# A change to a kernel

A Trainium2 kernel in raw Bass. Each change is traced through the code before it is run; then its result is given, and at the end why.

## The inputs

From the reference program:

~~~python
kernel_name = 'mk_gnn_resnorm_d2_gnn_r8_30dd6c'
~~~

The reference program's inputs, by name, type and shape:

~~~text
x: float32 [6250, 128]
src: int32 [106250]
dst: int32 [106250]
edge_attr_3: float32 [106250, 3]
edge_type_4: int32 [106250]
edge_weight: float32 [106250]
L0_gnn_W_up0: float32 [32, 32]
L0_gnn_W_up1: float32 [32, 32]
L0_gnn_mlp_w0: float32 [8, 64]
L0_gnn_mlp_b0: float32 [64]
L0_gnn_mlp_w1: float32 [64, 64]
L0_gnn_mlp_b1: float32 [64]
L0_gnn_mlp_w2: float32 [64, 128]
L0_gnn_mlp_b2: float32 [128]
L0_gnn_W_out0: float32 [64, 32]
L0_gnn_W_out1: float32 [64, 32]
L1_gnn_W1: float32 [4, 256, 128]
L1_gnn_b1: float32 [4, 128]
L1_gnn_W2: float32 [4, 128, 128]
L1_gnn_b2: float32 [4, 128]
L1_gnn_attn_w: float32 [4, 256]
L1_gnn_attn_b: float32 [4]
L1_gnn_w_ih: float32 [384, 128]
L1_gnn_w_hh: float32 [384, 128]
L1_gnn_b_ih: float32 [384]
L1_gnn_b_hh: float32 [384]
L1_gnn_ln_gamma: float32 [128]
L1_gnn_ln_beta: float32 [128]
~~~

## The kernel

This version passes the check below. Parts that the changes do not touch are left out, as marked.

~~~python
import concourse.bass as bass
from concourse import mybir
from concourse.alu_op_type import AluOpType as ALU
from contextlib import ExitStack
P = 128
N = 6250
E = 106250
H = 128
MUL = 32
NB = 8
T = 4
WIN = 32
# ... lines 13 to 20 left out
NT = -(-N // P)
NP = NT * P
NACC = NP + 16
NACC0 = NP + P
GRP = 7
NG = NT // GRP
PW = H + 1
HID = 64
ECH = 16
SPC = STEPS // (ECH // 2)
HALF = P * TPS // 2
LN_EPS = 1e-5
OUT_OF_RANGE = 1024.0
UN = 2 * P
UNITS = 23
LAST = UN * UNITS
BOUND = (NT - 1) * P
CH = 3
CHUNKS = -(-NT // CH)
AHEAD = CHUNKS - 3 * SLOTS
END = NT - UN * UNITS // P
# ... lines 42 to 57 left out
class Own:
    def __init__(self, eng, sem):
        self.eng, self.sem, self.n = eng, sem, 0
    def did(self, ins):
        self.n += 1
        ins.then_inc(self.sem, 1)
        return self.n
    def then(self, ins):
        self.eng.wait_ge(self.sem, self.did(ins))
# ... lines 67 to 77 left out
def build(nc, a, out):
    top = ExitStack()
    with top:
        m = Mem(nc, top)
        k = dict(
            acc=m.sb("acc", [P, T * NACC]),
# ... lines 84 to 91 left out
            part=m.sb("part", [P, 1]), one=m.sb("one", [P, 1]), minus_half=m.sb("minus_half", [P, 2]),
            gate=m.sem("gate"), last_st=m.sem("last_st"),
            idx1=m.sb("idx1", [P, SLOTS, TPS], u32), idx_in1=m.sems("idx_in1", SLOTS),
        )
        dram = dict(
            emb=nc.dram_tensor("emb_d", [2 * NB, (STEPS + 1) * HALF], f32).ap(),
            length=nc.dram_tensor("length_d", [3 * ECH, SPC * HALF], bf16).ap(),
# ... lines 99 to 104 left out
            p_tab=nc.dram_tensor("p_tab_d", [NP * T, PW], f32).ap(),
# ... lines 106 to 131 left out
def first_mlp(m):
    return dict(
        h1=m.sb("h1", [P, HALF]), h2=m.sb("h2", [P, HALF]),
        ps_h=m.ps("ps_h", [P, HALF]), ps_x=m.ps("ps_x", [P, 512]), ps_w=m.ps("ps_w", [P, 2, TPS, H]),
# ... lines 136 to 159 left out
def node_views(k, later):
    at = 2 * NACC0
    v = {}
    for name, n in (("sums", 2 * UN), ("x_in", UN), ("x1", UN), ("x1_t", UN), ("p_buf", 2 * T * PW), ("w_out", 2 * H), ("bias", T * PW // 2), ("bias_r", T * PW // 2),
                    ("x_in_e", END * P), ("x1_e", END * P), ("x1_te", END * P), ("p_buf_e", END * T * PW)):
        v[name] = k["acc"][:, at:at + n]
        at = at + n
# ... lines 167 to 170 left out
    for name in ("p_buf", "p_buf_e"):
# ... lines 172 to 175 left out
    early = v["p_buf_e"].rearrange("p b n -> p (b n)")[0:3, :]
# ... lines 177 to 186 left out
    for part, tab in enumerate((w["w_p"], w["w_q"])):
# ... lines 188 to 202 left out
def split3(e, own, src, hi, mid, lo, rest):
# ... lines 204 to 207 left out
    own.then(e.tensor_copy(lo, rest))
SPANS = [slice(lo * HALF, hi * HALF) for lo, hi in ((0, SPC // 2), (SPC // 2, SPC))]
def powers(k):
    return k["acc"][:, 2 * NACC0:2 * NACC0 + SPC * HALF]
def store_powers(e, dram, k, emb_st, n):
    span = SPANS[n]
    first, steps = span.start // HALF, (span.stop - span.start) // HALF
    for g in range(ECH // 2):
        at_step = SPC * g + first
        e.dma_start(dram["emb"][:, at_step * HALF:(at_step + steps) * HALF],
                    powers(k)[2 * NB * g:2 * NB * (g + 1), span]).then_inc(emb_st, 16)
def prepare(nc, a, k, dram, w, mlp):
    with ExitStack() as ctx:
        m = Mem(nc, ctx)
        acc = k["acc"]
        cols = SPC * HALF
        at = 2 * NACC0
        emb = powers(k)
        vec = acc[:, at + cols:at + cols + 3 * TILES].rearrange("p (t c) -> p t c", c=3)
        vec2 = acc[:, at + cols + 3 * TILES:at + cols + 6 * TILES].rearrange("p (t c) -> p t c", c=3)
# ... lines 228 to 239 left out
        cleared = keys + 4096
# ... lines 241 to 247 left out
        dst_r, type_r = (acc[0:rows, n * row:(n + 1) * row] for n in range(2))
        start_r = acc[0:rows, 2 * row:2 * row + PPS]
        key_r = acc[0:rows, KEY_AT:keys].bitcast(bf16)
# ... lines 251 to 257 left out
        x_t = [vec.rearrange("p t c -> p (t c)")[:, 0:XT], acc[:, 0:XT], acc[:, row:row + XT]]
        x_t += [w["gx"][:, u].rearrange("p t f -> p (t f)")[:, 0:XT] for u in range(SLOTS)]
        own_tab = m.sb("tab", [P, OWN_TABS, GRP, H])
        y_flat = w["y"][:].rearrange("p t c -> p (t c)")
        tab = [own_tab[:, g] for g in range(OWN_TABS)]
        tab += [y_flat[:, n * XT:(n + 1) * XT].rearrange("p (t f) -> p t f", f=H) for n in range(NG - OWN_TABS)]
        by_act, by_sync = (0, 2, 4), (1, 3, 5, 6)
        ps_m = mlp["ps_w"]
        ps_b = [mlp["ps_h"], mlp["ps_x"], m.ps("ps_b", [P, HALF])]
        early = SPANS[0].stop // HALF
        mlp_ok = m.sem("mlp_ok")
        def bank(s):
            return ps_b[s % BANKS if s < early else 1 + s % 2]
        of_row, of_i, of_at = (m.sb(n, [3 * ECH, c], dt) for n, c, dt in (
            ("of_row", P, bf16), ("of_i", 1, i32), ("of_at", 1, f32)))
        of_d, of_g = (free[0:3 * ECH, 3 * TILES - (n + 1) * P:3 * TILES - n * P] for n in range(2))
        ld_len, ld_dst, ld_type, ld_vec, ld_w, ld_up, ld_b2 = (m.sem(n) for n in (
            "ld_len", "ld_dst", "ld_type", "ld_vec", "ld_w", "ld_up", "ld_b2"))
        ld_x = m.sems("ld_x", NG)
        clear, gate = m.sem("clear"), k["gate"]
        v_own, s_own, g_own = (m.sem(n) for n in ("v_own", "s_own", "g_own"))
        len_ok, exp_ok, norm_ok, root_ok, idx_ok = (m.sem(n) for n in ("len_ok", "exp_ok", "norm_ok", "root_ok", "idx_ok"))
        stored, mm_ok, tab_ok = (m.sem(n) for n in ("stored", "mm_ok", "tab_ok"))
        tab_st, len_st = m.sem("tab_st"), m.sem("len_st")
        wide_mm, centre_ok = (m.sem(n) for n in ("wide_mm", "centre_ok"))
        def load_rows_t(e, g):
            e.dma_start(x_t[g], a["x_t"][:, g * XT:(g + 1) * XT]).then_inc(ld_x[g], 16)
        with nc.Block(no_gpsimd_drain=True) as block:
            @block.sync
            def _(e):
                e.dma_start(length, a["length"].rearrange("e (q n) -> (e q) n", q=WIDE)).then_inc(ld_len, 16)
                for g in by_sync:
                    load_rows_t(e, g)
                for u in range(SLOTS):
                    e.dma_start(w["idx"][:, u, :], a["src"].bitcast(u32)[:, u * TPS:(u + 1) * TPS])\
                        .then_inc(w["idx_in"][u], 16)
                for name in ("w0", "w1", "w2", "b0", "b1"):
                    e.dma_start(w[name][:], a["mlp_" + name]).then_inc(ld_w, 16)
                e.dma_start(b2f[:].rearrange("p t n -> p (t n)"), a["mlp_b2"].to_broadcast([3, 4 * P])).then_inc(ld_b2, 16)
                by_row = [dram["length"][ECH * r:ECH * (r + 1), :].rearrange("e (q n) -> (e q) n", q=WIDE) for r in range(3)]
                for r in range(3):
                    e.wait_ge(len_ok, r + 1)
# ... lines 300 to 308 stand in the diff
                e.dma_start(dst_r.bitcast(i32), a["dst_row"]).then_inc(ld_row, 16)
                e.dma_start(type_r.bitcast(i32), a["type_row"]).then_inc(ld_row, 16)
                e.dma_start(start_r.bitcast(i32), a["start"].rearrange("o (j q) -> (o j) q", q=PPS))\
                    .then_inc(ld_row, 16)
                e.wait_ge(clear, 1)
                e.dma_start(dram["emb"][:, STEPS * HALF:], k["zero"][0:2 * NB, :]).then_inc(stored, 16)
                e.wait_ge(exp_ok, 1)
                store_powers(e, dram, k, emb_st, 0)
                e.wait_ge(exp_ok, len(SPANS))
                e.wait_ge(stored, 16 * 3)
                e.wait_ge(ld_w, 16 * 5)
            @block.scalar
            def _(e):
                def node_rows(g):
                    e.wait_ge(mm_ok, g + 1)
                    e.activation(tab[g], ps_m[:, g % 2, 0:GRP, :], ACT.Copy, scale=float(MUL) ** -0.5)\
                        .then_inc(tab_ok, 1)
                def square(s):
                    if s == 0:
                        e.wait_ge(centre_ok, 1)
                    e.wait_ge(wide_mm, s + 1)
                    e.activation(emb[:, s * HALF:(s + 1) * HALF], bank(s)[:], ACT.Square, bias=centre[:],
                                 scale=float(NB - 1)).then_inc(s_own, 1)
                def power(n):
                    e.wait_ge(s_own, spans[n].stop // HALF)
                    e.activation(emb[:, spans[n]], emb[:, spans[n]], ACT.Exp, scale=-0.5).then_inc(exp_ok, 1)
                e.dma_start(w_up[:], a["w_up"]).then_inc(ld_up, 16)
                for g in by_act:
                    load_rows_t(e, g)
                def zero(lo, hi):
                    e.activation(acc[:, lo:hi], k["zero"][:, 0:1].to_broadcast([P, hi - lo]), ACT.Copy)
                e.preload_act_table(ACT.Exp)
                e.wait_ge(clear, 1)
                zero(keys, cleared)
                for g in range(NG):
                    node_rows(g)
                for s in range(early):
                    square(s)
                power(0)
                square(early)
                square(early + 1)
                e.preload_act_table(ACT.Silu)
                layer0_silu(e, w, mlp, 1, 1)
                square(early + 2)
                layer0_silu(e, w, mlp, 2, 1)
                square(early + 3)
                e.wait_ge(norm_ok, 1)
                e.activation(norm2[:], norm2[:], ACT.Sqrt, scale=1.0 / 3.0).then_inc(root_ok, 1)
                e.preload_act_table(ACT.Silu)
                layer0_silu(e, w, mlp, 1, 2)
                square(early + 4)
                layer0_silu(e, w, mlp, 2, 2)
                square(early + 5)
                square(early + 6)
                power(1)
                e.wait_ge(idx_ok, 1)
                e.dma_start(dram["p_idx"], p_idx).then_inc(stored, 16)
                e.dma_start(dram["q_idx"], q_idx).then_inc(stored, 16)
                e.wait_ge(row_ok, 1)
                e.dma_start(dram["key_row"], key_r).then_inc(row_st, 16)
            @block.gpsimd
            def _(e):
                own = Own(e, g_own)
                own.then(e.iota(centre_i[:], pattern=[[0, 1]], base=0, channel_multiplier=1))
                own.then(e.iota(k["iota"][:], pattern=[[1, P]], base=0, channel_multiplier=0,
                                allow_small_or_imprecise_dtypes=True))
                e.memset(k["zero"][:], 0.0).then_inc(clear, 1)
                own.then(e.iota(over_i[:], pattern=[[0, 1]], base=1, channel_multiplier=1))
                own.then(e.iota(over[:], pattern=[[UN, LTILES // (2 * SLOTS * PPS) + 1], [0, SLOTS * PPS]],
                                base=-2 * UN, channel_multiplier=0, allow_small_or_imprecise_dtypes=True))
                own.then(e.iota(hit[:, 0:LTILES // 2], pattern=[[CH * P, LTILES // (2 * PPS)], [0, PPS]],
                                base=CH * P - WIN, channel_multiplier=0, allow_small_or_imprecise_dtypes=True))
                own.then(e.iota(k["part"][:], pattern=[[0, 1]], base=0, channel_multiplier=1,
# ... lines 382 to 389 stand in the diff
                                         fill=1.0, base=0, pattern=[[-1, P]], channel_multiplier=1))
                for g in range(NG):
# ... lines 392 to 397 stand in the diff
                    e.wait_ge(w["idx_in"][u], 16)
                    e.sem_inc(gate, 1)
                    gather_step(e, w["idx"], dram["node0"], w["gx"], w["landed"], u)
            @block.vector
            def _(e):
                own = Own(e, v_own)
                e.wait_ge(g_own, 2)
                own.then(e.tensor_scalar(of_i[:], centre_i[0:3 * ECH, :], ECH - 1, None, ALU.bitwise_and))
                own.then(e.tensor_scalar(of_at[:], of_i[:], float(NB), None, ALU.mult))
                own.then(e.tensor_scalar(of_d, k["iota"][0:3 * ECH, :], of_at[:], None, ALU.subtract))
                own.then(e.tensor_scalar(of_g, of_d, 0.0, None, ALU.is_ge))
                own.then(e.scalar_tensor_tensor(of_row[:], of_d, float(NB), of_g, ALU.is_lt, ALU.mult))
                own.then(e.tensor_scalar(centre_i[:], centre_i[:], NB - 1, None, ALU.bitwise_and))
                e.tensor_scalar(centre[:], centre_i[:], -1.0, None, ALU.mult).then_inc(centre_ok, 1)
                e.wait_ge(ld_len, 16)
                own.then(e.tensor_scalar(norm2[:], length, 1.0, OUT_OF_RANGE, ALU.is_gt, ALU.mult))
                own.then(e.scalar_tensor_tensor(length, length, 0.0, norm2[:], ALU.max, ALU.add))
                for r, source in enumerate((length, norm2[:], norm2[:])):
                    if r > 0:
                        own.then(e.tensor_tensor(norm2[:], length if r == 1 else norm2[:], len_parts[r - 1], ALU.subtract))
                    own.then(e.tensor_copy(len_parts[r], source))
                    e.sem_inc(len_ok, 1)
                e.wait_ge(g_own, 6)
                own.then(e.tensor_scalar(over_i[:], over_i[:], P - SLOTS, None, ALU.bitwise_and))
                own.then(e.tensor_scalar(over_r[:], over_i[:], float(UN // SLOTS), -2.0 * UN, ALU.mult, ALU.add))
                own.then(e.tensor_scalar(over_r[:], over_r[:], float(BOUND), None, ALU.min))
                own.did(e.tensor_scalar(full_r[:], k["part"][:], float(CH * P), float(CH * P - WIN), ALU.mult, ALU.add))
                own.did(e.memset(k["one"][:], 1.0))
                own.did(e.memset(w["ones"][:], 1.0))
                e.wait_ge(ld_w, 16 * 5)
                own.did(e.tensor_scalar(w["w0"][:], w["w0"][:], float(NB) ** 0.5, None, ALU.mult))
                e.wait_ge(ld_b2, 16)
                b2_all = b2f[:].rearrange("p t n -> p (t n)")
                split3(e, own, b2_all, *(part[:] for part in b2_parts), b2_all)
                for r in range(3):
                    own.then(e.tensor_scalar(b2_of[:, r:r + 1], k["part"][0:3, :], float(r), None, ALU.is_equal))
                own.then(e.tensor_scalar(w["b2"][:], b2_parts[0][:], b2_of[:, 0:1], None, ALU.mult))
                for r in range(1, 3):
                    own.then(e.scalar_tensor_tensor(w["b2"][:], b2_parts[r][:], b2_of[:, r:r + 1], w["b2"][:],
                                                    ALU.mult, ALU.add))
                e.sem_inc(mlp_ok, 1)
                e.wait_ge(ld_dst, 16 * 2)
                own.did(e.tensor_copy(dstf[:], dst_i[:]))
                own.then(e.tensor_copy(startf[:], start_i))
                pairs = "p (g t) -> p g t"
                of_step = startf[:].rearrange("p (j q) -> p j q", q=PPS)[:, :, 0]
                own.then(e.scalar_tensor_tensor(startf[:], past, float(BOUND), startf[:], ALU.min, ALU.max))
                own.then(e.tensor_tensor(startf[:], startf[:], hit[:, 0:LTILES // 2], ALU.min))
                own.did(e.tensor_copy(k["start"][:], startf[0:1, :]))
                own.did(e.tensor_tensor(w["dloc"][:].rearrange(pairs, t=TPS), dstf[:].rearrange(pairs, t=TPS),
                                        spread(of_step, 2, TPS), ALU.subtract))
                own.then(e.tensor_tensor(k["dloc"][:].rearrange(pairs, t=2), dstf[:].rearrange(pairs, t=2),
                                         spread(startf[:], 2, 2), ALU.subtract))
                e.wait_ge(ld_vec, 16)
                e.wait_ge(len_st, 16 * 3)
                for some in quarters:
                    own.did(e.tensor_tensor(vec2[:, some], vec[:, some], vec[:, some], ALU.mult))
                e.wait_ge(v_own, own.n)
                e.tensor_reduce(norm2[:], vec2, AX.X, ALU.add).then_inc(norm_ok, 1)
                e.wait_ge(ld_type, 16 * 2)
                own.then(e.tensor_copy(k["typef"][:], type_i[:]))
                own.did(e.scalar_tensor_tensor(p_idx, src_i[:], float(T), k["typef"][:], ALU.mult, ALU.add))
                own.then(e.scalar_tensor_tensor(q_idx, dstf[:], float(T), k["typef"][:], ALU.mult, ALU.add))
                e.sem_inc(idx_ok, 1)
                e.wait_ge(tab_st, 16 * NG)
                e.wait_ge(root_ok, 1)
                own.then(e.tensor_scalar(norm2[:], norm2[:], 1e-12 / 3.0 ** 0.5, None, ALU.add))
                own.then(e.reciprocal(norm2[:], norm2[:]))
                for some in quarters:
                    own.did(e.tensor_tensor(w["y"][:, some], vec[:, some], spread(norm2[:, some], 2, 3), ALU.mult))
                e.wait_ge(ld_row, 16 * 3)
                own.then(e.tensor_scalar(start_r.bitcast(i32), start_r.bitcast(i32), over_r[0:rows, :], full_r[0:rows, :],
                                         ALU.max, ALU.min))
                by_pair = "p (q n) -> p q n"
                own.then(e.tensor_tensor(dst_r.rearrange(by_pair, q=PPS), dst_r.bitcast(i32).rearrange(by_pair, q=PPS),
                                         spread(start_r.bitcast(i32), 2, 2 * P), ALU.subtract))
                own.then(e.scalar_tensor_tensor(key_r, dst_r, float(T), type_r.bitcast(i32), ALU.mult, ALU.add))
                e.sem_inc(row_ok, 1)
                own.did(e.memset(acc[:, 0:KEY_AT], 0.0))
            @block.tensor
            def _(e):
                def node_rows(g):
                    e.wait_ge(ld_x[g], 16)
                    if g >= 2:
                        e.wait_ge(tab_ok, g - 1)
                    for t in range(GRP):
                        last = e.matmul(ps_m[:, g % 2, t, :], x_t[g][:, t * P:(t + 1) * P], w_up[:],
                                        start=True, stop=True)
                    last.then_inc(mm_ok, 1)
                def widen(s):
                    if s == 0:
                        e.wait_ge(ld_len, 16 * 2)
                    if s >= BANKS:
                        e.wait_ge(s_own, (s - BANKS if s < early else s - 2) + 1)
                    e.matmul(bank(s)[:], of_row[:], narrow[:, s * HALF:(s + 1) * HALF], start=True,
                             stop=True).then_inc(wide_mm, 1)
                e.wait_ge(clear, 1)
                for _ in range(WARM):
                    e.matmul(mlp["ps_x"][:], k["zero"][:, 0:P], k["zero"][:], start=True, stop=True)
                e.wait_ge(ld_up, 16)
                for g in range(NG):
                    node_rows(g)
                for s in range(early + 2):
                    widen(s)
                def first(j):
                    e.matmul(mlp["ps_h"][:], w["w0"][:], emb[0:2 * NB, j * HALF:(j + 1) * HALF], start=True, stop=True)\
                        .then_inc(mlp["h1_mm"], 1)
                e.wait_ge(mlp_ok, 1)
                e.wait_ge(tab_ok, NG)
                e.wait_ge(exp_ok, 1)
                first(0)
                widen(early + 2)
                layer0_second(e, w, mlp, 1)
                widen(early + 3)
                layer0_third(e, w, mlp, 0, 1)
                first(1)
                widen(early + 4)
                layer0_second(e, w, mlp, 2)
                widen(early + 5)
# ... lines 517 to 524 left out
def gather_step(e, idx, table, buf, landed, h, tiles=range(TPS)):
# ... lines 526 to 590 left out
def edges0(nc, a, k, dram, w, later, v, mlp, left):
    with ExitStack() as ctx:
        m = Mem(nc, ctx)
        idx, gx, idx_in, landed = (w[n] for n in ("idx", "gx", "idx_in", "landed"))
        emb = m.sb("emb0", [2 * NB, 2, HALF])
        msgs = [Messages(m, str(h)) for h in range(2)]
        hot = m.sb("hot0", [P, 2, TPS, P])
        stats, mv, rstd = m.sb("stats0", [P, END, 6]), m.sb("mv0", [P, END, 2]), m.sb("rstd0", [P, END])
# ... lines 599 to 605 left out
        used, half_ok, plain_ok, ws_ok, y_ok, own, sum_mm, acc_own = (
            m.sem(n) for n in ("used", "half_ok", "plain_ok", "ws_ok", "y_ok", "own0", "sum_mm", "acc_own"))
        later_ld, iota_ok, w_ok, w_own, sums_ok = (m.sem(n) for n in ("later_ld", "iota_ok", "w_ok", "w_own0",
                                                                                "sums_ok0"))
        o_mm, x_ld, x_used, own_x, var_ok, root_ok, x1_ok, t_mm, t_ok, p_mm, p_even, p_odd = (
            m.sem(n + "_0") for n in ("o_mm", "x_ld", "x_used", "own_x", "var_ok", "root_ok", "x1_ok",
                                      "t_mm", "t_ok", "p_mm", "p_even", "p_odd"))
        x1_st, xt_st, p_st, pad_st = (m.sem(n + "_0") for n in ("x1_st", "xt_st", "p_st", "pad_st"))
# ... lines 614 to 617 left out
        p_g = dram["p_tab"].rearrange("(t p y) f -> p t (y f)", p=P, y=T)
        acc = k["acc"][:, 0:2 * NACC0].rearrange("p (b n) -> p b n", b=2)
# ... lines 620 to 624 left out
        TWO, ONE = slice(0, END - 1), slice(END - 1, END)
        parts = slice(0, FIRST_PART), slice(FIRST_PART, FULL)
        with nc.Block(no_gpsimd_drain=True) as block:
            @block.sync
            def _(e):
                def load_idx(j, u):
                    e.dma_start(idx[:, u, :], src_v[:, bass.ds(j * TPS, TPS)]).then_inc(idx_in[u], 16)
                def load_emb(j, h):
                    e.wait_ge(h1_mm, j + 4)
                    e.dma_start(emb[:, h, :], dram["emb"][:, bass.ds(j * HALF + 5 * HALF, HALF)]).then_inc(emb_in[h], 16)
# ... lines 635 to 638 left out
                def store_tables(g):
                    e.wait_ge(p_even, g * 2 + 2)
                    e.sem_inc(gate_x, 1)
                    e.wait_ge(p_odd, g * 2 + 3)
                    e.sem_inc(gate_x, 1)
                    e.dma_start(p_g[:, bass.ds(g * UB, UB), :], v["p_buf"]).then_inc(p_st, 16)
# ... lines 645 to 652 left out
                def steps(i, unit, before, last=False, idx_from=0):
                    for u in range(SLOTS):
                        if not last and u >= idx_from:
                            e.wait_ge(landed[u], i * (16 * TPS) + 16 * TPS)
                            load_idx(i * SLOTS + (u + SLOTS), u)
                        if not last:
                            load_emb(i * SLOTS + u, 1 - u % 2)
                        if before and u == 1:
                            store_tables(i - (LAG + 1))
                        if unit and u == 2:
                            if not last:
                                load_x(i - (LAG - 1))
                            store_x1(i - LAG)
                        if unit and u == 3:
                            store_x1_t(i - LAG)
                def early_idx(u):
                    e.wait_ge(landed[u], 16 * TPS)
                    load_idx(SLOTS + u, u)
                for u in range(SLOTS - 2):
                    early_idx(u)
                store_powers(e, dram, k, mlp["emb_st"], 1)
                e.wait_ge(mlp["emb_st"], 16 * ECH)
                for h in range(2):
                    e.dma_start(emb[:, 1 - h, :], dram["emb"][:, (h + 3) * HALF:(h + 4) * HALF]).then_inc(emb_in[1 - h], 16)
                early_idx(SLOTS - 2)
                assert load_later(e, a, later, v, later_ld) == N_LATER
                e.dma_start(dram["x1_t"][:, NP:], k["zero"][:, 0:CHUNKS * CH * P - NP]).then_inc(pad_st, 16)
                e.sem_inc(x_used, 1)
                for s in (x1_st, xt_st, p_st):
                    e.sem_inc(s, 16)
                load_x(0)
                for u in range(SLOTS):
                    e.dma_start(k["idx1"][:, u, :], dram["p_idx"][:, u * TPS:(u + 1) * TPS]).then_inc(k["idx_in1"][u], 16)
                steps(0, False, False, idx_from=SLOTS - 1)
                with e.Fori(1, LAG) as i:
                    steps(i, False, False)
                steps(LAG, True, False)
                with e.Fori(LAG + 1, LOOPS - 1) as i:
                    steps(i, True, True)
# ... lines 692 to 718 stand in the diff
                e.wait_ge(idx_in[SLOTS - 1], 16)
                e.sem_inc(gate, 1)
                gather_step(e, idx, dram["node0"], gx, landed, SLOTS - 1)
                gather_loop(e, idx, idx_in, dram["node0"], gx, landed, used, gate, last_landed)
                left.run(e, "gpsimd", left.flag(e, "gpsimd"))
            @block.scalar
            def _(e):
                def components(j, h, tiles):
                    for t in tiles:
                        last = msgs[h].by_component(e, t, w["y"][:, bass.ds(j * TPS + t, 1), :]
                                                    .rearrange("p t c -> p (t c)"))
                    return last
                CLEAR = (T * NACC - v["end"]) // (LAG * SLOTS)
                assert CLEAR * LAG * SLOTS == T * NACC - v["end"]
                def clear_high(j):
                    e.wait_ge(mlp["emb_st"], 16 * ECH)
                    e.activation(k["acc"][:, bass.ds(j * CLEAR + v["end"], CLEAR)],
                                 k["zero"][:, 0:1].to_broadcast([P, CLEAR]), ACT.Copy)
                def copy_sums(g, added):
                    e.wait_ge(acc_own, added + 2)
                    e.wait_ge(o_mm, g + 1)
                    e.sem_inc(gate_x, 1)
                    e.activation(v["sums"], acc[:, :, bass.ds(g * UN, UN)], ACT.Copy).then_inc(sums_ok, 1)
                def clear_sums(g):
                    e.wait_ge(sums_ok, g + 1)
                    e.sem_inc(gate_x, 1)
                    e.activation(acc[:, :, bass.ds(g * UN, UN)], k["zero"][:].rearrange("p (b n) -> p b n", b=2),
                                 ACT.Copy)
                def root(value, tiles):
                    e.wait_ge(var_ok, value)
                    e.activation(rstd[:, tiles], rstd[:, tiles], ACT.Sqrt).then_inc(root_ok, 1)
                def nodes_t(g):
                    e.wait_ge(t_mm, g + 1)
                    e.wait_ge(xt_st, g * 16 + 16)
                    e.activation(v["x1_t"], ps_x[:, 0:UN], ACT.Copy).then_inc(t_ok, 1)
                def table_out(g, t, bank=ps_x[:]):
                    e.wait_ge(p_mm, g * 4 + (2 * t + 2))
                    if t == 0:
                        e.wait_ge(p_st, g * 16 + 16)
                    e.activation(v["p_buf"][:, t, HW:2 * HW], bank[:, 0:HW], ACT.Copy).then_inc(p_odd, 1)
# ... lines 759 to 795 left out
                def end_out(t):
                    e.wait_ge(p_mm, 4 * UNITS + 2 * t + 2)
                    e.activation(v["p_buf_e"][:, t, HW:2 * HW], ends[2 * t + 1][:, 0:HW], ACT.Copy).then_inc(p_odd, 1)
                table_out(UNITS - 1, 0, unit_bank[1])
                root(UNITS + 1, TWO)
                table_out(UNITS - 1, 1, unit_bank[3])
                end_copy(0, TWO)
                root(UNITS + 2, ONE)
                flag = left.flag(e, "scalar")
                end_out(0)
                end_copy(1, ONE)
# ... lines 807 to 810 left out
            def _(e):
# ... lines 812 to 828 left out
                def nodes_out(g):
                    e.wait_ge(sums_ok, g + 1)
                    e.wait_ge(p_odd, g * 2 + 1)
# ... lines 832 to 839 left out
                def table(g, t, b):
                    if b == 1:
                        e.wait_ge(p_even, g * 2 + (t + 1))
                    elif t == 1:
                        e.wait_ge(p_odd, g * 2 + 2)
# ... lines 845 to 847 left out
                def end_sums(added, part, tiles):
                    e.wait_ge(acc_own, added)
                    for t in range(tiles.start, tiles.stop):
                        last = node_sums(acc[:, :, LAST + t * P:LAST + (t + 1) * P], ps_a[:, 0, t - tiles.start, :])
# ... lines 852 to 898 left out
                e.sem_inc(p_odd, 1)
# ... lines 900 to 911 left out
                end_sums(STEPS + 1, 0, TWO)
# ... lines 913 to 920 left out
                e.wait_ge(p_even, 2 * UNITS - 1)
                end_turn(0, TWO)
                unit_half(3)
                end_sums(STEPS + 3, 1, ONE)
                e.wait_ge(t_ok, UNITS + 1)
                e.wait_ge(p_odd, 2 * UNITS)
                end_half(0)
                e.wait_ge(p_even, 2 * UNITS)
                end_half(1)
                e.wait_ge(p_odd, 2 * UNITS + 1)
                end_half(2)
                end_turn(1, ONE)
# ... lines 933 to 938 left out
            def _(e):
# ... lines 940 to 943 left out
                def add(j, h, part=0):
                    e.load([reg], k["start"][0:1, bass.ds(j * PPS, 1)])
                    at = acc[:, :, bass.ds(e.snap(reg, min_val=0, max_val=N), P)]
# ... lines 947 to 974 left out
                def table_out(g, t, bank=ps_x[:]):
# ... lines 976 to 978 left out
                    e.tensor_tensor(v["p_buf"][:, t, 0:HW], bank[:, 0:HW], v["bias_r"], ALU.add).then_inc(p_even, 1)
                def weights(own_w):
                    w_out, w_p, w_q = v["w_out"], later["w_p"], later["w_q"]
                    e.wait_ge(later_ld, 16 * N_LATER)
                    own_w.did(e.tensor_copy(v["bias_f"][:, :, H], later["att_b"][:]))
# ... lines 984 to 994 left out
                        own_w.then(e.tensor_scalar(row_of[:, r:r + 1], k["part"][0:3, :], float(r), None, ALU.is_equal))
# ... lines 996 to 1003 left out
                def hits():
                    own_w = Own(e, w_own)
                    own_w.did(e.scalar_tensor_tensor(k["key"][:], k["typef"][:], float(WIN), k["dloc"][:],
# ... lines 1007 to 1081 left out
                e.memset(k["acc"][:, KEY_AT:KEY_AT + TPS * P // 2], 0.0).then_inc(acc_own, 1)
# ... lines 1083 to 1100 left out
                residual(v["x1_e"][:, TWO, :], ps_a[:, 0, 0:END - 1, :], v["x_in_e"][:, TWO, :], (pad_st, 32), UNITS, TWO)
                add(STEPS - 1, 1)
                last_second(1)
                normalise(v["x1_e"], UNITS, TWO)
                table_out(UNITS - 1, 1, unit_bank[2])
                add(STEPS - 1, 1, 1)
                residual(v["x1_e"][:, ONE, :], ps_a[:, 0, 0:1, :], v["x_in_e"][:, ONE, :], (pad_st, 32), UNITS + 1, ONE)
                normalise(v["x1_e"], UNITS + 1, ONE)
                flag = left.flag(e, "vector")
                for t in range(END):
                    e.wait_ge(p_mm, 4 * UNITS + 2 * t + 1)
                    e.tensor_tensor(v["p_buf_e"][:, t, 0:HW], ends[2 * t][:, 0:HW], v["bias_r"], ALU.add)\
                        .then_inc(p_even, 1)
                left.run(e, "vector", flag)
class Turns:
    def __init__(self, turn, gate):
        self.turn, self.gate = turn, gate
    def length(self, plan):
        return sum(x[0] * self.length(x[1]) if isinstance(x[0], int) else 1 for x in plan)
    def emit(self, e, name, plan, done=0, index=()):
        for x in plan:
            if isinstance(x[0], int):
                count, body = x
                size = self.length(body)
                with e.Fori(0, count) as r:
                    self.emit(e, name, body, r * size + done, (*index, r))
                done = done + count * size
            else:
                who, work = x
                if who == name:
                    e.wait_ge(self.turn, done + 1)
                    e.sem_inc(self.gate, 1)
                    work(e, index).then_inc(self.turn, 1)
                done = done + 1
class Left:
    def __init__(self, k, m, layer, plan):
        self.k, self.layer, self.turns = k, layer, Turns(m.sem("turn"), m.sem("turn_gate"))
        self.plan = [(who, lambda e, _: e.nop()) for who in ("gpsimd", "scalar", "tensor", "vector")] + plan
    def flag(self, e, name):
        flag = e.alloc_register(f"left{self.layer}_{name}")
        e.load([flag], self.k["n_left"][0:1, self.layer:self.layer + 1])
        return flag
# ... lines 1143 to 1149 stand in the diff
    e.wait_ge(sem, value)
    e.sem_inc(turn_nop, 1)
    return e.nop()
def gather_all(e, idx, table, buf, sem):
    for t in range(TPS):
        e.indirect_dma_start(out=buf[:, t, :], out_offset=None, in_=table,
                             in_offset=bass.IndirectOffsetOnAxis(ap=idx[:, t:t + 1], axis=0)).then_inc(sem, 16)
def leftover0(nc, a, k, dram, w, v):
    with ExitStack() as ctx:
        m = Mem(nc, ctx)
        idx, emb = m.sb("idx_l", [P, TPS], u32), m.sb("emb_l", [2 * NB, HALF])
        gx, msgs = m.sb("gx_l", [P, TPS, H]), Messages(m, "_l")
        h1, h2 = m.sb("h1_l", [P, HALF]), m.sb("h2_l", [P, HALF])
        hot, at_node = m.sb("hot_l", [P, TPS, P]), m.sb("at_node", [P, TPS])
        ps_h, ps_w, ps_a = m.ps("ps_hl", [P, HALF]), m.ps("ps_wl", [P, TPS, H]), m.ps("ps_al", [P, 2, P])
        dst = m.sb("dst_l", [P, TPS], i32)
        x_row, x1_t, p_buf = m.sb("x_row_l", [P, H]), m.sb("x1_tl", [P, P]), m.sb("p_buf_l", [P, 1, T * PW])
        stats, mv, rstd = (m.sb(n + "_l", [P, c]) for n, c in (("stats", 6), ("mv", 2), ("rstd", 1)))
        ps_p, out_l = m.ps("ps_pl", [P, 2, 512]), m.sem("out_l")
        p_g = dram["p_tab"].rearrange("(t p y) f -> p t (y f)", p=P, y=T)
        in_l, gather_l, nop = m.sem("in_l"), m.sem("gather_l"), m.sem("nop_l")
        src_v = a["src"].bitcast(u32)
        acc = k["acc"][:, 0:2 * NACC0].rearrange("p (b n) -> p b n", b=2)
        wt, x = tiles_of(ps_w[:]), tiles_of(gx[:])
        def load(e, index):
            j, = index
            e.dma_start(emb[:], dram["emb"][:, bass.ds(j * HALF, HALF)]).then_inc(in_l, 16)
            e.dma_start(idx[:], src_v[:, bass.ds(j * TPS, TPS)]).then_inc(in_l, 16)
            e.dma_start(dst[:], a["dst"][:, bass.ds(j * TPS, TPS)]).then_inc(in_l, 16)
            return arrived(e, in_l, j * 48 + 48, nop)
        def gather(e, index):
            gather_all(e, idx, dram["node0"], gx, gather_l)
            return arrived(e, gather_l, index[0] * (16 * TPS) + 16 * TPS, nop)
        def messages(e, index):
            e.tensor_copy(at_node[:], dst[:])
            msgs.ws_product(e, wt, x[:, :, 0, :])
            msgs.w0_product(e, wt, x[:, :, 0, :])
            msgs.w2_product(e, wt, x[:, :, 1:4, :])
            return msgs.vy_product(e, x[:, :, 1:4, :], w["y"][:, bass.ds(index[0] * TPS, TPS), :])
# ... lines 1189 to 1201 left out
        def add(e, index):
            at = acc[:, :, bass.ds(index[1] * P, P)]
# ... lines 1204 to 1224 left out
        def store(e, index):
# ... lines 1226 to 1228 left out
            e.dma_start(p_g[:, bass.ds(index[0], 1), :], p_buf[:]).then_inc(out_l, 16)
            return arrived(e, out_l, index[0] * 48 + 48, nop)
        every_node = [
            ("sync", load_nodes),
            ("scalar", lambda e, index: e.activation(v["sums"][:, :, 0:P], acc[:, :, bass.ds(index[0] * P, P)], ACT.Copy)),
# ... lines 1234 to 1249 left out
        return Left(k, m, 0, [("vector", lambda e, _: e.memset(k["acc"][:, 0:2 * NACC0], 0.0)), (STEPS, [
# ... lines 1251 to 1259 left out
            (NT, [("vector", match), ("tensor", sums), ("vector", add)]),
        ]), (NT, every_node), ("vector", lambda e, _: e.memset(k["acc"][:], 0.0))])
def leftover1(nc, a, k, dram, w, out):
    with ExitStack() as ctx:
# ... lines 1264 to 1273 left out
        acc = k["acc"][:].rearrange("p (t n) -> p t n", t=T)
# ... lines 1275 to 1311 left out
        def add(e, index):
            at = acc[:, :, bass.ds(index[1] * P, P)]
# ... lines 1314 to 1322 left out
        def node_sums(e, index):
            nodes = bass.ds(index[0] * P, P)
            for t in range(T):
                e.matmul(ps_g[:, 0:P], w["w2"][:, t, :], acc[:, t, nodes], start=t == 0, stop=False)
# ... lines 1327 to 1374 left out
        return Left(k, m, 1, [("gpsimd", lambda e, _: e.memset(k["acc"][:], 0.0)),
# ... lines 1376 to 1380 left out
            (NT, [("vector", match), ("vector", match_type), ("tensor", sums), ("vector", add)]),
        ]), (NT, every_node)])
# ... lines 1383 to 1387 left out
def edges1(nc, k, dram, later, nodes, out, left):
    with ExitStack() as ctx:
# ... lines 1390 to 1406 left out
        iota, part = ps_row[:, 2 * PPS * WIN:2 * PPS * WIN + P], ps_row[:, 3 * P:3 * P + 1]
# ... lines 1408 to 1410 left out
        (used, hot_ok, hx_ok, e_mm, pre_ok, score_ok, hid_ok, sc_ok, sum_mm, acc_own, score_own, zero_ok) = (
            m.sem(n + "_1") for n in ("used", "hot_ok", "hx_ok", "e_mm", "pre_ok", "score_ok", "hid_ok",
                                      "sc_ok", "sum_mm", "acc_own", "score_own", "zero_ok"))
# ... lines 1414 to 1431 left out
        first_buf = k["acc"][:, 2 * NACC0:first_end].rearrange("p (b n) -> p b n", n=T * PW)
# ... lines 1433 to 1440 left out
        acc = k["acc"][:].rearrange("p (t n) -> p t n", t=T)
# ... lines 1442 to 1455 left out
        minus_half = k["minus_half"]
        def own_count(g, z):
            return 0 if z is last_rest else g
        def own_f_count(g, z):
            return own_count(g, z) * OWN_F - (1 if z is first_rest else 0)
        with nc.Block(no_gpsimd_drain=True) as block:
            def load_windows(e, regs, j, h):
                for p, start in enumerate(run_starts(e, k, j, regs)):
                    e.dma_start(win[:, h, p, :], dram["q_tab"][bass.ds(start * T, P), :]).then_inc(win_in[h], 16)
            def load_row(e, j, h):
                e.dma_start(key_row[:, h, :], dram["key_row"][bass.ds(j, 1), :].to_broadcast([P, TPS * P]))\
                    .then_inc(row_in[h], 16)
            def load_idx(e, j, u):
                e.dma_start(idx[:, u, :], dram["p_idx"][:, bass.ds(j * TPS, TPS)]).then_inc(idx_in[u], 16)
            @block.sync
            def _(e):
                regs = start_registers(e, "window")
                def load_xq(c):
                    e.dma_start(xq[c % 2], dram["x1_t"][:, c * (CH * P):(c + 1) * (CH * P)]).then_inc(xq_ld[c % 2], 16)
                def next_xq(c):
                    if c + 2 < CHUNKS:
                        e.wait_ge(q_mm, 2 * CH * (c + 1))
                        load_xq(c + 2)
                def store_first(c):
                    next_xq(c)
                    e.wait_ge(q_ev, 2 * CH * (c + 1) + 2)
                    if c >= CH:
                        e.wait_ge(q_first[c % CH], 16 * (c // CH))
                    e.dma_start(q_g[:, c * CH:(c + 1) * CH, :], first_buf[:, c * CH:(c + 1) * CH, :])\
                        .then_inc(q_first[c % CH], 16)
                def store_table(c):
                    for s in range(CH):
                        if s == CH - 1:
                            next_xq(c)
                        e.wait_ge(q_ev, 2 * (CH * c + s) + 4)
                        e.dma_start(q_g[:, c * CH + s, :], q_buf[:, s, :]).then_inc(q_st[s], 16)
                for s in q_st:
                    e.sem_inc(s, 16)
                for c in range(2):
# ... lines 1495 to 1501 stand in the diff
                store_first(0)
                for h in range(2):
                    e.wait_ge(hx_ok, h + 1)
                    load_row(e, h + 2, h)
                e.wait_ge(q_first[0], 16)
                load_windows(e, regs, 0, 0)
                store_first(1)
                e.wait_ge(q_first[1], 16)
                load_windows(e, regs, 1, 1)
                for u in range(2):
                    early_idx(u)
                for c in range(2, AHEAD):
                    if c == AHEAD - 1:
                        early_idx(2)
                    store_first(c)
                early_idx(3)
                for c in range(AHEAD, CHUNKS):
                    store_table(c)
                for s in range(CH):
                    e.wait_ge(q_st[s], 16 * (CHUNKS - AHEAD + 1))
                def load_x_t(g, n, z):
                    e.dma_start(z["x_t"][:, 0:n], dram["x1_t"][:, bass.ds(g * UN, n)]).then_inc(xt_ld, 16)
                def load_x_row(g, n, z):
                    e.dma_start(z["x_row"][:, 0:n // P, :], x1_g[:, bass.ds(g * (UN // P), n // P), :]).then_inc(xr_ld, 16)
                def store(g, n, z):
                    e.wait_ge(y_ok, g + 1)
                    e.dma_start(out_g[:, bass.ds(g * (UN // P), n // P), :], z["mid"][:, 0:n // P, :]).then_inc(y_st, 16)
                for s in (xt_used, xr_used):
                    e.sem_inc(s, 1)
                e.sem_inc(y_st, 16)
                e.wait_ge(xt_used, 1)
                load_x_t(0, UN, usual)
                e.wait_ge(xr_used, 1)
                load_x_row(0, UN, usual)
                with e.Fori(1, UNITS) as g:
                    e.wait_ge(xt_used, g + 1)
                    load_x_t(g, UN, usual)
                    store(g - 1, UN, usual)
                    e.wait_ge(xr_used, g + 1)
# ... lines 1541 to 1679 left out
            def _(e):
# ... lines 1681 to 1687 left out
                def node_sums(g, n, steps_done, z=usual):
# ... lines 1689 to 1693 left out
                    for t in range(T):
                        e.matmul(z["sums"][:, 0:n], w2[:, t, :], acc[:, t, nodes], start=t == 0, stop=False)
# ... lines 1696 to 1809 left out
            def _(e):
# ... lines 1811 to 1822 left out
                def adds(j, h):
                    starts = run_starts(e, k, j, regs)
                    e.wait_ge(sum_mm, j + 1)
                    for p in range(PPS):
                        at = acc[:, :, bass.ds(starts[p], WIN)]
# ... lines 1828 to 1834 left out
                def clear_first(lo, hi):
                    for c in range(lo, hi):
                        e.wait_ge(q_first[c % CH], 16 * (c // CH + 1))
                    some = slice(lo * CH, hi * CH)
# ... lines 1839 to 1998 left out
                e.tensor_copy(part, k["part"][:]).then_inc(iota_ok, 1)
# ... lines 2000 to 2006 left out
                sums0 = k["acc"][:, 0:2 * NACC0].rearrange("p (b n) -> p b n", b=2)
# ... lines 2008 to 2050 left out
def lay_out(np, inputs):
# ... lines 2052 to 2061 left out
    arrays = {
        "x": flat(inputs["x"], 0.0, NP),
        "x_t": flat(inputs["x"], 0.0, NP).reshape(P, NT, H).transpose(2, 1, 0).reshape(H, NP),
# ... lines 2065 to 2071 left out
        "length": length.transpose(0, 3, 1, 2, 4).reshape(ECH, SPC * HALF),
# ... lines 2073 to 2089 left out
    for half in range(2):
        lo, hi = HID * half, HID * (half + 1)
        arrays["mlp_w0"][NB * half:NB * (half + 1), lo:hi] = inputs[L0 + "mlp_w0"]
        arrays["mlp_w1"][lo:hi, lo:hi] = inputs[L0 + "mlp_w1"]
        arrays["mlp_w2"][lo:hi, P * half:P * (half + 1)] = inputs[L0 + "mlp_w2"]
# ... lines 2095 to 2099 left out
~~~

## The check

Each version is built for the chip and then run in the instruction-level simulator with its race detector on. The run must end, and the outputs must be finite and agree with the reference within bounds. A version can fail by a data race, a semaphore race, a deadlock, NaN or inf, wrong values, a read of memory that it has not written, or a refusal by the build. The simulator fills memory that was never written with NaN and refuses most reads of bytes that still belong to an earlier tile. The race detector takes semaphore waits and drains, with what follows from them, as order. Queue order serves between TensorE's matmuls and transposes, except in the row-tile case below; on another engine it does not order a compute instruction's write after an earlier compute instruction's read, whatever the distance. It also counts as data races, when nothing orders them, two engines on one PSUM bank and 32-partition quadrant, reads included; two matmuls from different row tiles of one tiling mode into one bank and quadrant; and two Pool instructions in which different Q7 cores both read or both write the same 16 partitions, the cores being counted from each operand's start partition. A wait on an engine's compute instruction covers its earlier compute instructions. Most reads of SBUF or PSUM bytes last written under another tensor's name are refused, padding included.

## Change 1, to the kernel above

~~~diff
--- before.py
+++ after.py
@@ -300,9 +300,9 @@
                     e.dma_start(by_row[r], len_parts[r]).then_inc(len_st, 16)
                 e.wait_ge(len_st, 16 * 3)
                 e.dma_start(narrow, dram["length"]).then_inc(ld_len, 16)
+                e.wait_ge(tab_st, 16 * NG)
                 e.dma_start(dst_i[:], a["dst"]).then_inc(ld_dst, 16)
                 e.dma_start(start_i, a["start"][:, 0:LTILES // 2].to_broadcast([P, LTILES // 2])).then_inc(ld_dst, 16)
-                e.wait_ge(tab_st, 16 * NG)
                 e.dma_start(vec, a["vec"]).then_inc(ld_vec, 16)
                 e.dma_start(type_i[:], a["type"]).then_inc(ld_type, 16)
                 e.dma_start(src_i[:], a["src"]).then_inc(ld_type, 16)
@@ -382,8 +382,6 @@
                                 allow_small_or_imprecise_dtypes=True))
                 e.memset(w["b2_1"][:], 0.0)
                 e.memset(k["minus_half"][:], -0.5)
-                for lo in range(cleared, at, HALF):
-                    e.memset(acc[:, lo:min(lo + HALF, at)], 0.0)
                 node0_g = dram["node0"].rearrange("(p t) f -> p t f", p=P)
                 own.then(e.memset(k["ident"][:], 0.0))
                 own.then(e.affine_select(out=k["ident"][:], in_=k["ident"][:], compare_op=ALU.not_equal,
@@ -392,6 +390,8 @@
                     e.wait_ge(tab_ok, g + 1)
                     e.sem_inc(gate, 1)
                     e.dma_start(node0_g[:, g * GRP:(g + 1) * GRP, :], tab[g]).then_inc(tab_st, 16)
+                for lo in range(cleared, at, HALF):
+                    e.memset(acc[:, lo:min(lo + HALF, at)], 0.0)
                 e.wait_ge(tab_st, 16 * NG)
                 e.sem_inc(gate, 1)
                 for u in range(SLOTS - 1):
@@ -692,27 +692,27 @@
                 e.dma_start(v["x_in_e"], x_g[:, NT - END:NT, :]).then_inc(pad_st, 16)
                 steps(LOOPS - 1, True, True, last=True)
                 store_tables(UNITS - 1)
-                def store_end(part, tiles, rows_st):
+                def store_end(part, tiles):
                     columns = slice(tiles.start * P, tiles.stop * P)
-                    for t in range(tiles.start, tiles.stop):
-                        e.wait_ge(p_even, 2 * UNITS + 1 + t)
-                        e.wait_ge(p_odd, 2 * UNITS + 2 + t)
-                        e.dma_start(p_g[:, NT - END + t, :], v["p_buf_e"][:, t, :]).then_inc(pad_st, 16)
                     e.wait_ge(x1_ok, UNITS + part + 1)
                     e.dma_start(x1_g[:, NT - END + tiles.start:NT - END + tiles.stop, :], v["x1_e"][:, tiles, :])\
-                        .then_inc(rows_st, 16)
+                        .then_inc(k["last_st"], 16)
                     e.wait_ge(t_ok, UNITS + part + 1)
                     e.dma_start(dram["x1_t"][:, LAST + columns.start:LAST + columns.stop], v["x1_te"][:, columns])\
-                        .then_inc(rows_st, 16)
+                        .then_inc(k["last_st"], 16)
                 flag = left.flag(e, "sync")
-                store_end(0, TWO, pad_st)
-                store_end(1, ONE, k["last_st"])
+                for t in range(END):
+                    e.wait_ge(p_even, 2 * UNITS + 1 + t)
+                    e.wait_ge(p_odd, 2 * UNITS + 2 + t)
+                    e.dma_start(p_g[:, NT - END + t, :], v["p_buf_e"][:, t, :]).then_inc(pad_st, 16)
+                store_end(0, TWO)
+                store_end(1, ONE)
                 e.wait_ge(later_ld, 16 * N_LATER)
                 for h in range(2):
                     e.wait_ge(emb_in[h], 16 * (STEPS // 2 - 1))
                 for s in (x1_st, xt_st, p_st):
                     e.wait_ge(s, 16 * (UNITS + 1))
-                e.wait_ge(pad_st, 16 * (4 + END))
+                e.wait_ge(pad_st, 16 * (2 + END))
                 left.run(e, "sync", flag)
             @block.gpsimd
             def _(e):
@@ -1143,7 +1143,7 @@
     def run(self, e, name, flag):
         with e.If_ne(flag, 0):
             if name == "sync":
-                e.wait_ge(self.k["last_st"], 32)
+                e.wait_ge(self.k["last_st"], 64)
                 e.sem_inc(self.turns.turn, 1)
             self.turns.emit(e, name, self.plan)
 def arrived(e, sem, value, turn_nop):
@@ -1495,7 +1495,7 @@
                     load_xq(c)
                 for h in range(2):
                     load_row(e, h, h)
-                e.wait_ge(k["last_st"], 32)
+                e.wait_ge(k["last_st"], 64)
                 def early_idx(u):
                     e.wait_ge(landed[u], 16 * TPS)
                     load_idx(e, SLOTS + u, u)
~~~

### Trace

1. The hunks in order.
 - Sync, `prepare`: `e.wait_ge(tab_st, 16 * NG)` moves ahead of the `dst_i` and `start_i` loads (semaphores `tab_st`, `ld_dst`).
 - Gpsimd, `prepare`: the memsets of `acc[:, cleared:at]` leave their place before `own.then(e.memset(k["ident"][:], 0.0))`.
 - Gpsimd, `prepare`: the same memsets reappear after the seven `node0_g` stores.
 - Sync, `edges0`: the three `p_buf_e` stores come first. The `x1_e` and `x1_te` stores of both parts now signal `last_st`, and the `pad_st` wait falls to `16 * (2 + END)`.
 - `Left.run`: the `last_st` wait becomes 64.
 - Sync, `edges1`: the `last_st` wait becomes 64.

2. Moved `tab_st` wait: can it deadlock? It needs 16*7 = 112. Gpsimd stores group g after `tab_ok` g+1. Scalar raises that after `mm_ok` g+1, and tensor raises that after `ld_x[g]`, `ld_up`, `clear` and, from g = 2, `tab_ok` g-1. The sync part of the `x_t` loads is issued at the top of sync's queue, the others on scalar's. Vector's wait `ld_dst, 16 * 2` comes after it has raised `mlp_ok` and all three `len_ok`. Scalar runs every `node_rows` before the squares. None of this needs `ld_dst`, so there is no cycle. The loads of `dst_i` and `start_i` only become later, and any overlay with a staging buffer becomes safer.

3. `pad_st` count. END = 49 - 256*23/128 = 3. The `x1_t` pad store and the `x_in_e` load give 32. The three table stores give 48, total 80 = 16*(2+3). Could the vector wait `(pad_st, 32)` in `residual` be met by a table store? The table stores wait for `p_even` 2*23+1 = 47, which vector raises in its final loop after both residuals. They cannot help meet 32.

4. `last_st` count. Two parts with two stores each give 4*16 = 64, and both waits ask for 64. Parts 0 and 1 wait for `x1_ok` 24 and 25 and for `t_ok` 24 and 25. Putting the table stores ahead only delays them, and no printed producer waits for these stores. The count closes.

5. The sources of part 0 are now still being read when `edges1` starts. NACC0 = 6272+128 = 6400, so the views begin at column 12800. Summing sizes: sums 512, x_in, x1 and x1_t 256 each, p_buf 1032, w_out 256, both biases 258 each, x_in_e 384. So `x1_e` is 16268 to 16652 and `x1_te` is 16652 to 17036. In `edges1`, `first_buf` puts tile t at 12800 + 516t. Part 0 therefore lies under tiles 6 and 7, and part 1 under tiles 7 and 8, all chunk 2.

6. Can chunk 2 be written before `last_st` reaches 64? Sync loads x1_t chunks 0 and 1 before the wait. Chunk 2 is loaded by `next_xq(0)`, called from `store_first(0)`, behind `e.wait_ge(k["last_st"], 64)`. The matmuls of tile 6 need that chunk, and the evacuation follows the matmul. The clears in `clear_first` wait for `q_first`. For DRAM, chunks 0 and 1 cover columns 0 to 767, while part 0 stores from LAST = 5888. The later loads on sync are behind the wait too. In the leftover path `sync` waits for 64 before it raises `turn`. This hunk closes where lines are printed.

7. Moved memsets: which line signals them? None carries a `then_inc`. In the old place `own.then(e.memset(k["ident"]...))` and `own.then(e.affine_select(...))` followed: gpsimd waited on its own later compute instructions, and a wait on an engine's compute instruction covers its earlier compute instructions. All memsets were finished before gpsimd could leave the block.

8. In the new place what follows is `e.wait_ge(tab_st, 16 * NG)`, `e.sem_inc(gate, 1)`, waits on `idx_in`, and `gather_step`. `tab_st` counts stores issued before the memsets, so it says nothing about them. `idx_in` comes from sync's loads. `sem_inc` is a separate increment; by the Trainium skill's PSUM page an increment on a sequencer-only instruction is not a completion signal, only dispatch.

9. Does the end of the block close it? It is `nc.Block(no_gpsimd_drain=True)`, so gpsimd is not drained there. Vector's last `own.did(e.memset(acc[:, 0:KEY_AT], 0.0))` and scalar's `zero(keys, cleared)` also end unwaited, but their engines are not the exempted one. On gpsimd every compute instruction was formerly followed by a self-wait before the exit.

10. Do the gathers close it? Consumers reach `acc` after `landed[u]`, through messages and `sum_mm`. `landed` is raised by DMA engines for a gather issued from gpsimd. The skill's DMA page says the increment shows that DMA's data has landed. It does not say that an issued DMA waits for earlier Pool writes to SBUF, and the GPSIMD page says consecutive Pool instructions are no barrier between cores and that ordering comes from the producer's completion semaphore. So the memset's completion is not implied by the gather's. Whether the detector nevertheless inherits Pool's earlier work through a gather is the one doubt.

11. Who touches the bytes next? `acc = k["acc"][:, 0:2 * NACC0]` in two planes, the second starting at column 6400 and ending at `at` = 12800. The memsets run in steps of HALF up to `at`, so their last chunks lie in the second plane. In `edges0` vector's `add` reads and writes `acc[:, :, bass.ds(start, P)]` over both planes, and scalar's `copy_sums` reads and `clear_sums` writes them. Vector's `add` over the memset columns is thus a cross-engine access with no printed wait on the memset. The exact value of `cleared` is left out, but the top end is `at`.

12. Weighing. The sync reorderings and the new counts close. The exposed place is the gpsimd memset of `acc[:, cleared:at]`: it lost the self-wait that covered it, and the block does not drain gpsimd. The later accumulation by vector on the same columns would be unordered on every schedule. The forecast is a data race, with doubt left by the gather chain and by what the block's exit does for gpsimd.

Verdict before the run: it fails with a data race (chance of passing: 30 in 100).

### Result

The version failed with a data race.

~~~text
RaceCondition: Single-core race (core 0)
READ(acc) without proper synchronization with prior op WRITE(acc) which is Pool instruction #24, but this READ is only synchronized with Pool instructions through #16.
Prior Instruction I-213 :  PL Memset out=[dt.float32@acc_set+6660:[[25152, 128], [1, 512]]] mode=Const constant=0 
Current Instruction I-4495 : DVE TensorTensor out=[dt.float32@acc_set:R[DVE_tmp_4498][[25152, 128], [6400, 2], [1, 128]]] in=[dt.float32@acc_set:R[DVE_tmp_4498][[25152, 128], [6400, 2], [1, 128]], dt.float32@ps_a_set+512:[[1024, 128], [1, 256]]] op=AluOpType.add  update:S[acc_own]++1
~~~

## Trying a fix

Steps 7, 8 and 11 found this fault: Pool #24 is I-213, a moved memset of 512 columns from 6660, in the second plane from 6400; I-4495 is vector's `add`. Its order through #16 stops short of #24, so the moved memset needs its own completion wait.

~~~diff
--- before.py
+++ after.py
@@ -392,5 +392,5 @@
                     e.dma_start(node0_g[:, g * GRP:(g + 1) * GRP, :], tab[g]).then_inc(tab_st, 16)
                 for lo in range(cleared, at, HALF):
-                    e.memset(acc[:, lo:min(lo + HALF, at)], 0.0)
+                    own.then(e.memset(acc[:, lo:min(lo + HALF, at)], 0.0))
                 e.wait_ge(tab_st, 16 * NG)
                 e.sem_inc(gate, 1)
~~~

Each memset now raises `g_own` and gpsimd waits for it before the gathers and the block's exit, as it did for `ident`. Vector's waits for 2 and 6 are unaffected: the new increments follow the self-waits on all earlier counts. No other engine has to act for these waits, so no deadlock arises. The remaining risk is a fault hidden by this race, perhaps in the `last_st` hunk, whose printed lines close. Chance of passing: 88 in 100.

The patched version passed the check.

The run confirms that a completion wait on the moved memsets removes the race. It does not confirm each sync hunk alone, and the patched version was not run on a chip. The patch cures the fault and keeps the memsets after the stores. It gives up overlap between successive memsets and with the gather issue; one self-wait after the last memset would have supplied the order that was missing.

## Why change 1 failed

The check takes semaphore waits and drains, with what follows from them, as order, and a wait on an engine's compute instruction covers its earlier compute instructions. Before the change, the `own.then` on the `ident` memset and on `affine_select` covered these memsets.

The Trainium skill's GPSIMD page says a Pool instruction's completion gates what waits on its semaphore and does not hold back the next Pool instruction. Whether a memset could really still be running at the add, many DMAs later, is not run and unclear.

The trace in hindsight. The forecast was right. Steps 7, 8 and 11 decided it. One side remark in step 9 is false: scalar's `zero(keys, cleared)` does not end unwaited. The later squares raise `s_own`, `power` makes scalar wait on `s_own`, and a wait on an engine's compute instruction covers its earlier compute instructions. The forecast did not rest on that remark.

Step 10 left one doubt, whether a gather carries Pool's earlier memsets; the message settles it against that. It also settles step 12's doubt about the block's exit, which did not order them.

`cleared` is printed as `keys + 4096` and the value of `keys` is left out, but the blamed columns lie in the range that step 11 needed. Steps 2 to 6, on the sync moves and the 64 and 80 counts, fit the patched version, which keeps those changes. Step 6 rests partly on left-out evacuation lines.

To carry over. When un-signalled instructions move past the last wait that covered them, check that a wait that counts them or a later compute instruction of their engine, or a drain of that engine, orders them before another engine touches the bytes; counts raised by DMAs issued before or after them did not serve here.
